# A change to a kernel

A Trainium2 kernel in Tile for eight cores. Each change is traced through the code before it is run; then its result is given, and at the end why.

## The inputs

From the reference program:

~~~python
kernel_name = 'mk_hybrid_d1_jaxref_r8_c76305'
~~~

The reference program's inputs, by name, type and shape, before any split over the cores:

~~~text
L0_attn_a_x: bfloat16 [4, 1024, 128]
L0_attn_a_Wq: bfloat16 [128, 128]
L0_attn_a_bq: bfloat16 [128]
L0_attn_a_Wk: bfloat16 [128, 128]
L0_attn_a_bk: bfloat16 [128]
L0_attn_a_Wv: bfloat16 [128, 128]
L0_attn_a_bv: bfloat16 [128]
L0_attn_a_Wo: bfloat16 [128, 128]
L0_attn_a_bo: bfloat16 [128]
L0_attn_a_layerscale: bfloat16 [128]
L0_attn_b_Wq: bfloat16 [128, 1024]
L0_attn_b_Wk: bfloat16 [128, 1024]
L0_attn_b_Wv: bfloat16 [128, 1024]
L0_attn_b_Wo: bfloat16 [1024, 128]
L0_ffn_ln_g: bfloat16 [128]
L0_ffn_ln_b: bfloat16 [128]
L0_ffn_router_w: bfloat16 [128, 8]
L0_ffn_eg: bfloat16 [8, 128]
L0_ffn_eb: bfloat16 [8, 128]
L0_ffn_W1: bfloat16 [8, 128, 512]
L0_ffn_b1: bfloat16 [8, 512]
L0_ffn_W2: bfloat16 [8, 128, 512]
L0_ffn_b2: bfloat16 [8, 512]
L0_ffn_Wo: bfloat16 [8, 512, 128]
L0_ffn_bo: bfloat16 [8, 128]
~~~

## The kernel

This version passes the check below.

~~~python
import math
import concourse.bass as bass
import concourse.tile as tile
import concourse.dve_ops as dops
from concourse import mybir
F32 = mybir.dt.float32
BF = mybir.dt.bfloat16
FP16 = mybir.dt.float16
ALU = mybir.AluOpType
ACT = mybir.ActivationFunctionType
AX = mybir.AxisListType
PSUM = bass.MemoryType.PSUM
EPS = 1e-5
def input_shard_spec():
    return {"L0_attn_a_x": (("core_a", "core_b"), None, None)}
class K:
    pass
def rsqrt(nc, c, out, var, n):
    nc.vector.tensor_scalar(out, var, EPS, None, ALU.add)
    nc.gpsimd.tensor_tensor(out, out, c.nhalf[:, 0:n], ALU.pow)
def stats(nc, pool, src, n, tag):
    st = pool.tile([128, n, 6], F32, name=f"st_{tag}", tag=f"st_{tag}")
    mv = pool.tile([128, n, 2], F32, name=f"mv_{tag}", tag=f"mv_{tag}")
    for i in range(n):
        nc.vector.bn_stats(st[:, i, :], src(i))
    for i in range(n):
        nc.vector.bn_aggr(mv[:, i, :], st[:, i, :])
    return mv
def ln_stats(nc, c, pool, src, n, tag):
    mv = stats(nc, pool, src, n, tag)
    rs = pool.tile([128, n], F32, name=f"rs_{tag}", tag=f"rs_{tag}")
    rsqrt(nc, c, rs[:], mv[:, :, 1], n)
    return mv, rs
def eye(nc, t, n=128):
    nc.gpsimd.memset(t, 0.0)
    nc.gpsimd.affine_select(out=t, in_=t, compare_op=ALU.not_equal, fill=1.0,
                            base=0, pattern=[[-1, n]], channel_multiplier=1)
def consts(nc, c, pool):
    c.idh = pool.tile([128, 128], FP16, name="idh")
    eye(nc, c.idh[:])
    c.cen = pool.tile([128, 128], FP16, name="cen")
    nc.vector.tensor_scalar(c.cen[:], c.idh[:], 1.0 / 128, None, ALU.subtract)
    c.nhalf = pool.tile([128, 16], F32, name="nhalf")
    nc.vector.memset(c.nhalf[:], -0.5)
    c.one = pool.tile([128, 16], F32, name="one")
    nc.vector.memset(c.one[:], 1.0)
    c.onesb = pool.tile([128, 128], BF, name="onesb")
    nc.vector.memset(c.onesb[:], 1.0)
def consts2(nc, c, pool):
    c.idb = pool.tile([128, 128], BF, name="idb")
    nc.gpsimd.tensor_copy(c.idb[:], c.idh[:])
    c.id32 = pool.tile([128, 128], F32, name="id32")
    nc.gpsimd.tensor_copy(c.id32[:], c.idh[:])
    c.ind = pool.tile([128, 16], BF, name="ind")
    nc.gpsimd.memset(c.ind[:], 1.0)
    nc.gpsimd.affine_select(out=c.ind[:], in_=c.ind[:], compare_op=ALU.is_ge, fill=0.0,
                            base=7, pattern=[[8, 16]], channel_multiplier=-1)
    c.m0 = pool.tile([128, 8, 16], F32, name="m0")
    nc.gpsimd.memset(c.m0[:], 1.0)
    nc.gpsimd.memset(c.m0[:, :, 0:1], 0.0)
    c.rr, c.d1 = [], []
    for k in range(2):
        c.rr.append(pool.tile([128, 8, 16], F32, name=f"rr{k}"))
        c.d1.append(pool.tile([128, 8, 16], F32, name=f"d1{k}"))
        nc.gpsimd.memset(c.rr[k][:], 0.0)
        nc.gpsimd.memset(c.d1[k][:], 0.0)
    c.sel = pool.tile([128, 8, 128], BF, name="sel")
    nc.gpsimd.tensor_copy(c.sel[:].rearrange("p g (j r) -> p (g j) r", r=8), c.idb[:, :, None].to_broadcast([128, 128, 8]))
def attn_a(tc, nc, c, ins, par, g):
    P = "L0_attn_a_"
    x = ins[P + "x"]
    with tc.tile_pool(name="aa", bufs=1) as p, tc.tile_pool(name="aaps", bufs=1, space=PSUM) as pp:
        xb = p.tile([128, 8, 128], BF, name="xb")
        W4 = p.tile([128, 4, 128], BF, name="W4")
        nc.sync.dma_start(out=xb[:, 0:4, :], in_=x[0, bass.ds(par * 512, 512), :].rearrange("(p i) d -> p i d", i=4))
        for j, n in enumerate(("Wq", "Wk", "Wv", "Wo")):
            nc.scalar.dma_start(out=W4[:, j, :], in_=ins[P + n][:, :])
        nc.sync.dma_start(out=xb[:, 4:8, :], in_=x[0, bass.ds((1 - par) * 512, 512), :].rearrange("(p i) d -> p i d", i=4))
        bcol = p.tile([128, 5], BF, name="bcol")
        for j, n in enumerate(("bq", "bk", "bv", "bo", "layerscale")):
            nc.sync.dma_start(out=bcol[:, j:j + 1], in_=ins[P + n][:, None])
        c.load_rest()
        sg = p.tile([128, 1], F32, name="sg")
        nc.scalar.activation(sg[:], c.one[:, 0:1], ACT.Sqrt)
        epst = p.tile([128, 1], F32, name="epst")
        nc.vector.memset(epst[:], EPS)
        nlog = p.tile([128, 1], F32, name="nlog")
        nc.vector.memset(nlog[:], -math.log(1024.0))
        ws = p.tile([128, 3], F32, name="ws")
        nc.vector.tensor_reduce(ws[:], W4[:, 0:3, :], AX.X, ALU.add)
        cv = p.tile([128, 3], F32, name="cv")
        nc.vector.tensor_sub(cv[:], bcol[:, 0:3], ws[:])
        nc.vector.tensor_scalar(cv[:], cv[:], 1.0 / 128, None, ALU.mult)
        b32 = p.tile([128, 2], F32, name="b32")
        nc.vector.tensor_copy(b32[:], bcol[:, 3:5])
        Wc = p.tile([128, 4, 128], FP16, name="Wc")
        for j in range(3):
            nc.vector.tensor_scalar(Wc[:, j, :], W4[:, j, :], cv[:, j:j + 1], None, ALU.add)
        nc.gpsimd.tensor_scalar(Wc[:, 3, :], W4[:, 3, :], b32[:, 1:2], None, ALU.mult)
        wps = pp.tile([128, 4, 128], F32, name="wps", tag="t2")
        for j in range(4):
            nc.tensor.matmul(wps[:, j, :], Wc[:, j, :], c.cen[:] if j < 2 else c.idh[:], start=True, stop=True)
        WT = p.tile([128, 4, 128], FP16, name="WT")
        nc.scalar.copy(WT[:], wps[:])
        st = p.tile([128, 8, 6], F32, name="st")
        mv = p.tile([128, 8, 2], F32, name="mv")
        rs = p.tile([128, 8], F32, name="rs")
        xn = p.tile([128, 8, 128], FP16, name="xn")
        xnT = p.tile([128, 8, 128], FP16, name="xnT")
        for h in range(2):
            for i in range(4 * h, 4 * h + 4):
                nc.vector.bn_stats(st[:, i, :], xb[:, i, :])
            for i in range(4 * h, 4 * h + 4):
                nc.vector.bn_aggr(mv[:, i, :], st[:, i, :])
            r = rs[:, 4 * h:4 * h + 4]
            nc.scalar.activation(r, mv[:, 4 * h:4 * h + 4, 1], ACT.Sqrt, bias=epst[:])
            nc.vector.reciprocal(r, r)
            for i in range(4 * h, 4 * h + 4):
                nc.vector.tensor_scalar(xn[:, i, :], xb[:, i, :], mv[:, i, 0:1], rs[:, i:i + 1], ALU.subtract, ALU.mult)
            tp = pp.tile([128, 4, 128], FP16, name="tp", tag=("t", "w2")[h])
            for i in range(4):
                nc.tensor.transpose(tp[:, i, :], xn[:, 4 * h + i, :], c.idh[:])
            nc.scalar.activation(xnT[:, 4 * h:4 * h + 4, :], tp[:], ACT.Identity, bias=c.one[:, 0:1])
        nc.scalar.activation(sg[:], rs[:, 4:5], ACT.Sigmoid)
        consts2(nc, c, g)
        dbo = p.tile([128, 128], FP16, name="dbo")
        nc.gpsimd.tensor_scalar(dbo[:], c.idh[:], b32[:, 0:1], b32[:, 1:2], ALU.mult, ALU.mult)
        qk = p.tile([128, 3, 512], FP16, name="qk")
        sq = p.tile([128, 3, 512], BF, name="sq")
        qps = pp.tile([128, 4, 128], F32, name="qps", tag="w", bufs=2)
        for i in range(4):
            nc.tensor.matmul(qps[:, i, :], xnT[:, i, :], WT[:, 0, :], start=True, stop=True)
        qt = p.tile([128, 4, 128], FP16, name="qt")
        nc.scalar.copy(qt[:], qps[:])
        qmv, qv = ln_stats(nc, c, p, lambda i: qps[:, i, :], 4, "q")
        qdg = p.tile([128, 4, 128], FP16, name="qdg")
        for i in range(4):
            nc.vector.tensor_scalar(qdg[:, i, :], c.idh[:], qv[:, i:i + 1], None, ALU.mult)
        v = p.tile([128, 8, 128], BF, name="v")
        kv = pp.tile([128, 8], F32, name="kv", tag="w3")
        rks = [p.tile([128, 4], F32, name=f"rk{h}") for h in range(2)]
        for h in range(2):
            kps = pp.tile([128, 512], F32, name="kps", tag="w", bufs=2)
            nc.tensor.matmul(kps[:], WT[:, 1, :], xnT[:, 4 * h:4 * h + 4, :], start=True, stop=True)
            nc.scalar.activation(sq[:, 1 + h, :], kps[:], ACT.Square)
            nc.vector.tensor_copy(qk[:, 1 + h, :], kps[:])
            for i in range(4):
                nc.tensor.matmul(kv[:, 4 * h + i:4 * h + i + 1], sq[:, 1 + h, i * 128:(i + 1) * 128], c.onesb[:, 0:1], start=True, stop=True)
            r = rks[h][:]
            nc.vector.tensor_scalar(r, kv[:, 4 * h:4 * h + 4], 128.0 * EPS, None, ALU.add)
            nc.gpsimd.tensor_tensor(r, r, c.nhalf[:, 0:4], ALU.pow)
        qT = pp.tile([128, 4, 128], F32, name="qT", tag="w2")
        for i in range(4):
            nc.tensor.matmul(qT[:, i, :], qt[:, i, :], qdg[:, i, :], start=True, stop=True)
        nc.vector.tensor_copy(qk[:, 0, :].rearrange("p (a b) -> p a b", a=4), qT[:])
        for h in range(2):
            vp = pp.tile([128, 4, 128], F32, name="vp", tag="t2")
            for i in range(4):
                nc.tensor.matmul(vp[:, i, :], xnT[:, 4 * h + i, :], WT[:, 2, :], start=True, stop=True)
            nc.scalar.copy(v[:, 4 * h:4 * h + 4, :], vp[:])
        at = p.tile([128, 8, 512], BF, name="at")
        oT = pp.tile([128, 512], F32, name="oT", tag="w2")
        bps = pp.tile([128, 128], F32, name="bps", tag="w3")
        nc.tensor.matmul(bps[:], c.onesb[:], dbo[:], start=True, stop=True)
        nc.vector.tensor_tensor(c.x1[:], xb[:, 0:4, :], bps[:, None, :].to_broadcast([128, 4, 128]), ALU.add)
        for k in range(8):
            s = pp.tile([128, 512], F32, name="s", tag="w", bufs=2)
            nc.tensor.matmul(s[:], qk[:, 1 + k // 4, (k % 4) * 128:(k % 4) * 128 + 128], qk[:, 0, :], start=True, stop=True)
            nc.scalar.activation(at[:, k, :], s[:], ACT.Sigmoid, bias=nlog[:], scale=rks[k // 4][:, k % 4:k % 4 + 1])
            nc.tensor.matmul(oT[:], v[:, k, :], at[:, k, :], start=(k == 0), stop=(k == 7))
        oTs = p.tile([128, 4, 128], BF, name="oTs")
        nc.vector.tensor_copy(oTs[:].rearrange("p a b -> p (a b)"), oT[:])
        pr = pp.tile([128, 4, 128], F32, name="pr", tag="t2")
        for i in range(4):
            nc.tensor.matmul(pr[:, i, :], oTs[:, i, :], WT[:, 3, :], start=True, stop=True)
        nc.vector.tensor_add(c.x1[:], c.x1[:], pr[:])
def ffn_dma(nc, c, ins, p, praw):
    P = "L0_ffn_"
    c.W1 = praw.tile([128, 8, 512], BF, name="W1")
    c.W2 = praw.tile([128, 8, 512], BF, name="W2")
    c.Wo = p.tile([128, 8, 4, 128], BF, name="Wo")
    c.e16 = p.tile([16, 128], BF, name="e16")
    nc.sync.dma_start(out=c.e16[0:8, :], in_=ins[P + "eg"][:, :])
    nc.sync.dma_start(out=c.e16[8:16, :], in_=ins[P + "eb"][:, :])
    c.b12 = p.tile([128, 2, 512], BF, name="b12")
    nc.vector.memset(c.b12[:], 0.0)
    nc.sync.dma_start(out=c.b12[0:8, 0, :], in_=ins[P + "b1"][:, :])
    nc.sync.dma_start(out=c.b12[0:8, 1, :], in_=ins[P + "b2"][:, :])
    for h in range(4):
        for t, n in ((c.W2, "W2"), (c.W1, "W1")):
            nc.sync.dma_start(out=t[:, 2 * h:2 * h + 2, :], in_=ins[P + n][2 * h:2 * h + 2].rearrange("e d h -> d e h"))
        if h == 0:
            c.rwb = p.tile([128, 8], BF, name="rwb")
            nc.sync.dma_start(out=c.rwb[:], in_=ins[P + "router_w"][:, :])
            c.gb = p.tile([1, 256], BF, name="gb")
            nc.sync.dma_start(out=c.gb[:, 0:128], in_=ins[P + "ln_g"][None, :])
            nc.sync.dma_start(out=c.gb[:, 128:256], in_=ins[P + "ln_b"][None, :])
    c.bo = p.tile([128, 128], BF, name="bo")
    nc.vector.memset(c.bo[:], 0.0)
    nc.sync.dma_start(out=c.bo[0:8, :], in_=ins[P + "bo"][:, :])
    for h in range(4):
        nc.sync.dma_start(out=c.Wo[:, 2 * h:2 * h + 2], in_=ins[P + "Wo"][2 * h:2 * h + 2].rearrange("e (p c) d -> p e c d", c=4))
def ffn_prep(nc, c, p, pp):
    c.rw = p.tile([128, 8], F32, name="rw")
    nc.gpsimd.tensor_copy(c.rw[:], c.rwb[:])
    c.lngb = p.tile([128, 2, 128], F32, name="lngb")
    gp = pp.tile([128, 256], F32, name="g", tag="h", bufs=6)
    nc.tensor.matmul(gp[:], c.onesb[0:1, :], c.gb[:], start=True, stop=True)
    nc.scalar.copy(c.lngb[:].rearrange("p a b -> p (a b)"), gp[:])
    t = pp.tile([128, 16], BF, name="tpe", tag="h", bufs=6)
    nc.tensor.transpose(t[:], c.e16[:], c.idb[0:16, 0:16])
    c.eT = p.tile([128, 16], F32, name="eT")
    nc.scalar.copy(c.eT[:], t[:])
    c.dT = p.tile([128, 8], F32, name="dT")
    nc.gpsimd.tensor_sub(c.dT[:], c.eT[:, 8:16], c.eT[:, 0:8])
    nc.gpsimd.tensor_scalar(c.dT[:], c.dT[:], 1.0 / 128, None, ALU.mult)
    c.b12s = p.tile([128, 2, 512], BF, name="b12s")
    nc.vector.tensor_scalar(c.b12s[:], c.b12[:], 1.0 / 128, None, ALU.mult)
    c.Wf = p.tile([128, 8, 2, 512], FP16, name="Wf")
def fold_weights(nc, c, p, pp):
    A = p.tile([128, 8, 128], FP16, name="A")
    for e in range(8):
        nc.gpsimd.tensor_scalar(A[:, e, :], c.idh[:], c.eT[:, e:e + 1], c.dT[:, e:e + 1], ALU.mult, ALU.add)
    for e in range(8):
        for j, W in ((1, c.W2), (0, c.W1)):
            w = pp.tile([128, 512], F32, name="wf", tag="h", bufs=6)
            nc.tensor.matmul(w[:], A[:, e, :], W[:, e, :], start=True, stop=False)
            nc.tensor.matmul(w[:], c.idb[:, e:e + 1].to_broadcast([128, 128]), c.b12s[:, j, :], start=False, stop=True)
            nc.scalar.copy(c.Wf[:, e, j, :], w[:])
def ffn(tc, nc, c, xin, xout, n, g):
    with tc.tile_pool(name=f"ff{n}", bufs=1) as p, tc.tile_pool(name=f"ffp{n}", bufs=1, space=PSUM) as pp:
        if n == 0:
            ffn_prep(nc, c, g, pp)
        mv = stats(nc, p, lambda i: xin[:, i, :], 4, "f0")
        r2 = p.tile([128, 4], F32, name="r2")
        nc.vector.tensor_scalar(r2[:], mv[:, :, 1], 1.0 + EPS, EPS * EPS, ALU.mult, ALU.add)
        nc.gpsimd.tensor_tensor(r2[:], r2[:], c.nhalf[:, 0:4], ALU.pow)
        xf = p.tile([128, 4, 128], F32, name="xf")
        for i in range(4):
            nc.vector.tensor_scalar(xf[:, i, :], xin[:, i, :], mv[:, i, 0:1], r2[:, i:i + 1], ALU.subtract, ALU.mult)
        nc.vector.tensor_mul(xf[:], xf[:], c.lngb[:, 0:1, :].to_broadcast([128, 4, 128]))
        nc.vector.tensor_add(xf[:], xf[:], c.lngb[:, 1:2, :].to_broadcast([128, 4, 128]))
        mv3, rs3 = ln_stats(nc, c, p, lambda i: xf[:, i, :], 4, "f3")
        xh = p.tile([128, 4, 128], FP16, name="xh")
        for i in range(4):
            nc.vector.tensor_scalar(xh[:, i, :], xf[:, i, :], mv3[:, i, 0:1], rs3[:, i:i + 1], ALU.subtract, ALU.mult)
        tp2 = pp.tile([128, 4, 128], FP16, name="tp2", tag="acc")
        for i in range(4):
            nc.tensor.transpose(tp2[:, i, :], xh[:, i, :], c.idh[:])
        xT = p.tile([128, 512], FP16, name="xT")
        nc.scalar.activation(xT[:].rearrange("p (a b) -> p a b", a=4), tp2[:], ACT.Identity, bias=c.one[:, 0:1])
        tp = pp.tile([128, 4, 128], F32, name="tp", tag="y")
        for i in range(4):
            nc.tensor.transpose(tp[:, i, :], xf[:, i, :], c.id32[:])
        xfT = p.tile([128, 4, 128], F32, name="xfT")
        nc.scalar.copy(xfT[:], tp[:])
        lgp = pp.tile([128, 4, 8], F32, name="lgp", tag="y")
        for i in range(4):
            nc.tensor.matmul(lgp[:, i, :], xfT[:, i, :], c.rw[:], start=True, stop=True)
        lg = p.tile([128, 4, 8], F32, name="lg")
        nc.vector.tensor_copy(lg[:], lgp[:])
        top = p.tile([128, 4, 8], F32, name="top")
        for i in range(4):
            nc.vector.max(top[:, i, :], lg[:, i, :])
        th = p.tile([128, 4], F32, name="th")
        g2 = p.tile([128, 4], F32, name="g2")
        nc.vector.tensor_sub(g2[:], top[:, :, 0], top[:, :, 1])
        nc.scalar.activation(th[:], g2[:], ACT.Tanh, scale=0.5)
        nc.vector.tensor_scalar(g2[:], th[:], -0.5, 0.5, ALU.mult, ALU.add)
        gate = p.tile([128, 4, 8], F32, name="gate")
        m1 = p.tile([128, 4, 8], F32, name="m1")
        bc = lambda t: t.to_broadcast([128, 4, 8])
        nc.vector.tensor_tensor(gate[:], lg[:], bc(top[:, :, 1:2]), ALU.is_ge)
        nc.vector.tensor_tensor(m1[:], lg[:], bc(top[:, :, 0:1]), ALU.is_ge)
        nc.vector.tensor_tensor(gate[:], gate[:], bc(g2[:, :, None]), ALU.mult)
        nc.vector.tensor_tensor(m1[:], m1[:], bc(th[:, :, None]), ALU.mult)
        nc.vector.tensor_add(gate[:], gate[:], m1[:])
        dg = p.tile([128, 8, 4, 128], FP16, name="dg")
        for e in range(8):
            nc.gpsimd.tensor_tensor(dg[:, e], c.idh[:, None, :].to_broadcast([128, 4, 128]),
                                    gate[:, :, e:e + 1].to_broadcast([128, 4, 128]), ALU.mult)
        if n == 0:
            fold_weights(nc, c, p, pp)
        acc = pp.tile([128, 4, 128], F32, name="acc", tag="acc")
        def second(e, hd):
            y = pp.tile([128, 4, 128], F32, name="y", tag="y")
            nc.tensor.matmul(y[:], c.idb[:, e:e + 1].to_broadcast([128, 128]), c.bo[:, None, :].to_broadcast([128, 4, 128]), start=True, stop=False, skip_group_check=True)
            for i in range(4):
                for k in range(4):
                    nc.tensor.matmul(y[:, i, :], hd[:, k, i * 128:(i + 1) * 128], c.Wo[:, e, k, :], start=False, stop=(k == 3), skip_group_check=True)
            yc = p.tile([128, 4, 128], FP16, name="yc", tag="yc", bufs=2)
            nc.vector.tensor_scalar(yc[:], y[:], 10000.0, -10000.0, ALU.min, ALU.max)
            return yc
        def gated(e, yc):
            for i in range(4):
                nc.tensor.matmul(acc[:, i, :], dg[:, e, i, :], yc[:, i, :], start=(e == 0 and i == 0), stop=(e == 7), skip_group_check=True)
        def layer1(st, j):
            e, kk = st // 2, st % 2
            ts = []
            for k in range(2):
                t = pp.tile([128, 512], F32, name=f"h{j}", tag="h", bufs=6)
                nc.tensor.matmul(t[:], c.Wf[:, e, j, :].rearrange("p (q k) -> p k q", k=4)[:, 2 * kk + k, :], xT[:], start=True, stop=True)
                ts.append(t)
            return ts
        def clipped(h2):
            cr = p.tile([128, 2, 512], FP16, name="cr", tag="cr", bufs=2)
            for k in range(2):
                nc.scalar.copy(cr[:, k, :], h2[k][:])
            cl = p.tile([128, 2, 512], FP16, name="cl", tag="cl", bufs=3)
            nc.vector.tensor_scalar(cl[:], cr[:], 20.0, -20.0, ALU.min, ALU.max)
            return cl
        cl = clipped(layer1(0, 1))
        hd, phd, yc = None, None, None
        for st in range(16):
            e, kk = st // 2, st % 2
            if kk == 0:
                phd, hd = hd, p.tile([128, 4, 512], FP16, name="hd", tag="hd", bufs=3)
            sl = p.tile([128, 2, 512], FP16, name="sl", tag="sl", bufs=3)
            nc.scalar.activation(sl[:], cl[:], ACT.Silu)
            if st < 15:
                cl = clipped(layer1(st + 1, 1))
            h1 = layer1(st, 0)
            for k in range(2):
                nc.vector.custom_op(dops.TENSOR_MUL_SAT, out=hd[:, 2 * kk + k, :], in0=h1[k][:], in1=sl[:, k, :], s0=10000.0, s1=-10000.0)
            if phd is not None:
                if kk == 0:
                    yc = second(e - 1, phd)
                else:
                    gated(e - 1, yc)
        prev = hd
        gated(7, second(7, prev))
        nc.vector.tensor_add(xout[:], xin[:], acc[:])
def weights_of(nc, c, pw, Mv, rL, rr, d1, tmp):
    nc.vector.tensor_tensor(rr[:, :, 0:15], Mv[:, :, 0:15], rL[:, :, 0:15], ALU.mult)
    nc.vector.tensor_copy(d1[:, :, 15], rL[:, :, 15])
    nc.vector.tensor_tensor_scan(tmp[:, ::-1], rr[:].rearrange("p a b -> p (a b)")[:, ::-1],
                                 d1[:].rearrange("p a b -> p (a b)")[:, ::-1], 0.0, ALU.mult, ALU.add)
def flash(tc, nc, c, p, KT, QT, V, oT, stat):
    ET = mybir.EngineType
    with tc.tile_pool(name="abw", bufs=1) as pw, tc.tile_pool(name="abp1", bufs=1, space=PSUM) as pp, \
            tc.manual_schedule(engines={ET.PE, ET.Activation, ET.DVE, ET.Pool}):
        st = {}
        def S(i, t):
            if i >= 8:
                return
            if t == 0:
                st[i] = K()
                st[i].E = pw.tile([128, 2, 8, 512], BF, name="E", tag="E", bufs=3)
            s = pp.tile([128, 2, 512], F32, name="s", tag="s", bufs=2)
            for h in range(2):
                nc.tensor.matmul(s[:, h, :], KT[64 * h:64 * h + 64, i, t * 128:(t + 1) * 128],
                                 QT[64 * h:64 * h + 64, i, :], start=True, stop=True)
            st[i].s = getattr(st[i], "s", {})
            st[i].s[t] = s
        def ex(i, t):
            nc.scalar.activation(st[i].E[:, :, t, :], st[i].s[t][:], ACT.Exp, scale=0.125)
        def Lsum(i, t):
            k = st[i]
            if t == 0:
                k.L = pp.tile([128, 8, 16], F32, name="L", tag="L")
            for h in range(2):
                for q in range(4):
                    nc.tensor.matmul(k.L[:, 4 * h + q, :], k.E[:, h, t, q * 128:(q + 1) * 128], c.ind[:],
                                     start=(t == 0 and h == 0 and q == 0), stop=(t == 7), skip_group_check=True)
        def mx(i, t):
            k = st[i]
            if t == 1:
                k.m = pw.tile([128, 2, 512], BF, name="m", tag="m", bufs=2)
                nc.vector.tensor_tensor(k.m[:], k.E[:, :, 0, :], k.E[:, :, 1, :], ALU.max)
            elif t > 1:
                nc.vector.tensor_tensor(k.m[:], k.m[:], k.E[:, :, t, :], ALU.max)
        def recL(k):
            k.rL = pw.tile([128, 8, 16], F32, name="rL", tag="rL", bufs=2)
            nc.vector.reciprocal(k.rL[:], k.L[:])
        def tpm(k):
            k.tp = pp.tile([128, 8, 128], BF, name="tpm", tag="x", bufs=2)
            for g in range(8):
                nc.tensor.transpose(k.tp[:, g, :], k.m[:, g // 4, (g % 4) * 128:(g % 4) * 128 + 128], c.idb[:])
        def runmax(i, k):
            bm = pw.tile([128, 128], F32, name="bm", tag="bm", bufs=2)
            nc.vector.tensor_reduce(bm[:], k.tp[:].rearrange("q g (j r) -> q (g j) r", r=8), AX.X, ALU.max)
            k.M = pw.tile([128, 8, 16], F32, name="M", tag="M", bufs=2)
            nc.vector.tensor_tensor_scan(k.M[:].rearrange("p a b -> p (a b)"), c.m0[:].rearrange("p a b -> p (a b)"), bm[:], 0.0, ALU.mult, ALU.max)
            nc.gpsimd.tensor_copy(stat[:, i, :, 0], k.M[:, :, 0])
            nc.gpsimd.tensor_copy(stat[:, i, :, 1], k.M[:, :, 15])
        def wts(i, k):
            k.w = pw.tile([128, 128], BF, name="w", tag="w", bufs=2)
            weights_of(nc, c, pw, k.M, k.rL, c.rr[i % 2], c.d1[i % 2], k.w)
        def wtr(k):
            k.wtp = pp.tile([128, 128], BF, name="wtp", tag="x", bufs=2)
            nc.tensor.transpose(k.wtp[:], k.w[:], c.idb[:])
        def wTc(k):
            k.wT = pw.tile([128, 128], BF, name="wT", tag="wT", bufs=2)
            nc.scalar.copy(k.wT[:], k.wtp[:])
        def expand(k, h):
            wp = pp.tile([128, 4, 128], F32, name="wp", tag="x", bufs=2)
            for q in range(4):
                nc.tensor.matmul(wp[:, q, :], c.sel[:, 4 * h + q, :], k.wT[:], start=True, stop=True)
            k.wp = getattr(k, "wp", {})
            k.wp[h] = wp
        def wcopy(k, h):
            if h == 0:
                k.wsb = pw.tile([128, 2, 512], BF, name="wsb", tag="wsb", bufs=2)
            nc.scalar.copy(k.wsb[:, h], k.wp[h][:].rearrange("p a b -> p (a b)"))
        def mul(k, t, eng):
            k.P = getattr(k, "P", {})
            d = eng is nc.vector
            k.P[t] = pw.tile([128, 2, 512], FP16, name="PD" if d else "PP", tag="PD" if d else "PP", bufs=6 if d else 5)
            eng.tensor_tensor(k.P[t][:], k.E[:, :, t], k.wsb[:], ALU.mult)
        def PV(i, t):
            k = st[i]
            n = getattr(k, "n", 0)
            if n == 0:
                k.o = pp.tile([128, 512], F32, name="ops", tag="o")
            for h in range(2):
                nc.tensor.matmul(k.o[64 * h:64 * h + 64, :], V[:, t, (2 * i + h) * 64:(2 * i + h + 1) * 64], k.P[t][:, h],
                                 start=(n == 0), stop=(n == 7))
            k.n = n + 1
        def outT(i):
            nc.scalar.copy(oT[:, i, :], st[i].o[:])
        nD = {6: 6, 7: 6}
        mulD = {8: {1: [0], 2: [1], 3: [2], 4: [3], 5: [4], 6: [5]}, 9: {0: [0, 1, 2, 3, 4, 5]}}
        pvs = {8: {2: [0], 3: [1, 6], 4: [2], 5: [3, 7], 6: [4], 7: [5]}, 9: {0: [0, 1], 1: [2, 3], 2: [4, 5], 3: [6, 7]}}
        mulD0 = {3: [0], 4: [1], 5: [2], 6: [3]}
        pvs0 = {3: [4], 4: [0], 5: [5, 1], 6: [2], 7: [3, 6]}
        S(0, 0)
        for i in range(10):
            for t in range(8):
                if t < 7:
                    S(i, t + 1)
                else:
                    S(i + 1, 0)
                if i < 8:
                    ex(i, t)
                a, b = st.get(i - 1), st.get(i - 2)
                if i >= 3 and i - 3 < 6 and t == 1:
                    PV(i - 3, 7)
                if i >= 3 and i - 3 < 6 and t == 2:
                    outT(i - 3)
                if i == 9 and t == 0:
                    outT(6)
                if a is not None:
                    if t == 0:
                        Lsum(i - 1, 7)
                        mx(i - 1, 7)
                        recL(a)
                    if t == 1:
                        tpm(a)
                        runmax(i - 1, a)
                if i < 8 and t >= 2:
                    if t == 2:
                        Lsum(i, 0)
                    Lsum(i, t - 1)
                    mx(i, t - 1)
                if b is not None:
                    for tt in mulD.get(i, mulD0).get(t, ()):
                        mul(b, tt, nc.vector)
                if a is not None:
                    if t == 2:
                        wts(i - 1, a)
                    if t == 4:
                        wtr(a)
                        wTc(a)
                    if t == 5:
                        expand(a, 0)
                        wcopy(a, 0)
                    if t == 6:
                        expand(a, 1)
                        wcopy(a, 1)
                    if t == 7:
                        for tt in range(nD.get(i - 1, 4), 8):
                            mul(a, tt, nc.gpsimd)
                if b is not None:
                    for tt in pvs.get(i, pvs0).get(t, ()):
                        PV(i - 2, tt)
        outT(7)
def flash_shifted(tc, nc, c, p, KT, QT, V, oT):
    with tc.tile_pool(name="abw2", bufs=1) as pw, tc.tile_pool(name="abp3", bufs=1, space=PSUM) as pp:
        for i in range(8):
            def scores(t, last):
                s = pp.tile([128, 2, 512], F32, name="s2", tag="s")
                for h in range(2):
                    nc.tensor.matmul(s[:, h, :], KT[64 * h:64 * h + 64, i, t * 128:(t + 1) * 128],
                                     QT[64 * h:64 * h + 64, i, :], start=True, stop=last, skip_group_check=True)
                return s
            mx = pw.tile([128, 2, 512], F32, name="mx2", tag="mx")
            for t in range(8):
                s = scores(t, True)
                if t == 0:
                    nc.vector.tensor_copy(mx[:], s[:])
                else:
                    nc.vector.tensor_tensor(mx[:], mx[:], s[:], ALU.max)
            mq = pw.tile([128, 8], F32, name="mq", tag="mq")
            for g in range(8):
                tp = pp.tile([128, 128], F32, name="tpf", tag="x")
                nc.tensor.transpose(tp[:], mx[:, g // 4, (g % 4) * 128:(g % 4) * 128 + 128], c.id32[:])
                nc.vector.tensor_reduce(mq[:, g:g + 1], tp[:], AX.X, ALU.max)
            mb = pw.tile([128, 8], BF, name="mb", tag="mb")
            nc.vector.tensor_scalar(mb[:], mq[:], -1.0, None, ALU.mult)
            mt = pp.tile([8, 128], BF, name="mt", tag="x")
            nc.tensor.transpose(mt[:], mb[:], c.idb[:])
            mT = pw.tile([8, 128], BF, name="mT", tag="mT")
            nc.vector.tensor_copy(mT[:], mt[:])
            E = pw.tile([128, 2, 8, 512], BF, name="E2", tag="E")
            for t in range(8):
                s = scores(t, False)
                for g in range(8):
                    nc.tensor.matmul(s[:, g // 4, (g % 4) * 128:(g % 4) * 128 + 128], c.idb[0:8, g:g + 1].to_broadcast([8, 128]), mT[:],
                                     start=False, stop=True, skip_group_check=True)
                nc.scalar.activation(E[:, :, t, :], s[:], ACT.Exp, scale=0.125)
            L = pp.tile([128, 8, 16], F32, name="L2", tag="L")
            for h in range(2):
                for q in range(4):
                    for t in range(8):
                        nc.tensor.matmul(L[:, 4 * h + q, :], E[:, h, t, q * 128:(q + 1) * 128], c.ind[:], start=(t == 0), stop=(t == 7))
            m = pw.tile([128, 2, 512], BF, name="m2", tag="m")
            nc.vector.tensor_tensor(m[:], E[:, :, 0, :], E[:, :, 1, :], ALU.max)
            for t in range(2, 8):
                nc.vector.tensor_tensor(m[:], m[:], E[:, :, t, :], ALU.max)
            tp = pp.tile([128, 8, 128], BF, name="tpm2", tag="x")
            for g in range(8):
                nc.tensor.transpose(tp[:, g, :], m[:, g // 4, (g % 4) * 128:(g % 4) * 128 + 128], c.idb[:])
            bm = pw.tile([128, 128], F32, name="bm2", tag="bm")
            nc.vector.tensor_reduce(bm[:], tp[:].rearrange("q g (j r) -> q (g j) r", r=8), AX.X, ALU.max)
            M = pw.tile([128, 8, 16], F32, name="M2", tag="M")
            nc.vector.tensor_tensor_scan(M[:].rearrange("p a b -> p (a b)"), c.m0[:].rearrange("p a b -> p (a b)"), bm[:], 0.0, ALU.mult, ALU.max)
            rL = pw.tile([128, 8, 16], F32, name="rL2", tag="rL")
            nc.vector.tensor_scalar(rL[:], L[:], 1e-30, None, ALU.max)
            nc.vector.reciprocal(rL[:], rL[:])
            w = pw.tile([128, 128], BF, name="w2", tag="w")
            weights_of(nc, c, pw, M, rL, c.rr[0], c.d1[0], w)
            wtp = pp.tile([128, 128], BF, name="wtp2", tag="x")
            nc.tensor.transpose(wtp[:], w[:], c.idb[:])
            wT = pw.tile([128, 128], BF, name="wT2", tag="wT")
            nc.vector.tensor_copy(wT[:], wtp[:])
            o = pp.tile([128, 512], F32, name="o2", tag="o")
            Pm = pw.tile([128, 2, 8, 512], FP16, name="Pm2", tag="Pm")
            for h in range(2):
                wp = pp.tile([128, 4, 128], F32, name="wp2", tag="x")
                for q in range(4):
                    nc.tensor.matmul(wp[:, q, :], c.sel[:, 4 * h + q, :], wT[:], start=True, stop=True)
                wsb = pw.tile([128, 512], BF, name="wsb2", tag="wsb")
                nc.vector.tensor_copy(wsb[:], wp[:].rearrange("p a b -> p (a b)"))
                nc.vector.tensor_tensor(Pm[:, h], E[:, h], wsb[:, None, :].to_broadcast([128, 8, 512]), ALU.mult)
                for t in range(8):
                    nc.tensor.matmul(o[64 * h:64 * h + 64, :], V[:, t, (2 * i + h) * 64:(2 * i + h + 1) * 64], Pm[:, h, t, :], start=(t == 0), stop=(t == 7))
            nc.vector.tensor_copy(oT[:, i, :], o[:])
def attn_b(tc, nc, c, ins, p, xin, xout):
    P = "L0_attn_b_"
    if True:
        Wq = c.Wqkv[:, 0]
        Wk = c.Wqkv[:, 1]
        Wv = c.Wqkv[:, 2]
        KT = p.tile([128, 8, 1024], FP16, name="KT")
        QT = p.tile([128, 8, 512], FP16, name="QT")
        V = p.tile([128, 8, 1024], FP16, name="V")
        with tc.tile_pool(name="ab0", bufs=1) as p0, tc.tile_pool(name="abp0", bufs=1, space=PSUM) as pp:
            gath = p0.tile([128, 8, 512], FP16, name="gath")
            xT = p0.tile([128, 512], FP16, name="xTb")
            xo = p0.tile([128, 2, 512], FP16, name="xo")
            mv, rs = ln_stats(nc, c, p, lambda i: xin[:, i, :], 4, "b0")
            xh = p0.tile([128, 4, 128], FP16, name="xhb")
            for i in range(4):
                nc.vector.tensor_scalar(xh[:, i, :], xin[:, i, :], mv[:, i, 0:1], rs[:, i:i + 1], ALU.subtract, ALU.mult)
            tp = pp.tile([128, 4, 128], FP16, name="tpx", tag="t")
            for i in range(4):
                nc.tensor.transpose(tp[:, i, :], xh[:, i, :], c.idh[:])
            qx = p0.tile([128, 512], FP16, name="qx")
            nc.scalar.copy(qx[:].rearrange("p (a b) -> p a b", a=4), tp[:])
            for i in range(4):
                nc.vector.tensor_copy(xT[:].rearrange("d (i m j r) -> d i j m r", i=4, m=2, j=8)[:, i],
                                      tp[:, i, :].rearrange("d (j m r) -> d j m r", j=8, m=2))
            with tc.collective(replica_groups=[list(range(8))], shared_outs=[gath[:]], sems=1) as cc:
                (recv,) = cc.sems
                inc = cc.remote_dma_broadcast_einops(gath[:], xT[:], remote_sem=recv, repeat="R p f -> S p R f")
                cc.wait_inc(recv, inc, acquire=[gath[:]])
            nc.sync.dma_start(out=xo[:], in_=gath[:, bass.ds(c.bat * 2, 2), :])
            xp = p0.tile([128, 8, 128], FP16, name="xp")
            for hb in range(2):
                nc.vector.tensor_copy(xp[:, :, hb * 64:(hb + 1) * 64], xo[:, hb, :].rearrange("d (t s) -> d t s", t=8))
            ev = [0]
            def evac(out, in_):
                ev[0] += 1
                (nc.scalar.copy if ev[0] % 2 else nc.vector.tensor_copy)(out, in_)
            for h2 in range(4):
                ps = pp.tile([128, 2, 512], F32, name="qp", tag="qp", bufs=3)
                for k in range(2):
                    hp = 2 * h2 + k
                    nc.tensor.matmul(ps[:, k, :], Wq[:, hp * 128:(hp + 1) * 128], qx[:], start=True, stop=True)
                evac(QT[:, 2 * h2:2 * h2 + 2, :], ps[:])
            for hp in range(8):
                ps = pp.tile([128, 2, 512], F32, name="kp", tag="qp", bufs=3)
                for hb in range(2):
                    nc.tensor.matmul(ps[:, hb, :], Wk[:, hp * 128:(hp + 1) * 128], xp[:, 4 * hb:4 * hb + 4, :], start=True, stop=True)
                evac(KT[:, hp, :].rearrange("p (a b) -> p a b", a=2), ps[:])
            for t in range(8):
                ps = pp.tile([128, 2, 512], F32, name="vp", tag="qp", bufs=3)
                for hb in range(2):
                    nc.tensor.matmul(ps[:, hb, :], xp[:, t, :], Wv[:, hb * 512:(hb + 1) * 512], start=True, stop=True)
                evac(V[:, t, :].rearrange("p (a b) -> p a b", a=2), ps[:])
        oT = p.tile([128, 8, 512], FP16, name="oT")
        stat = p.tile([128, 8, 8, 2], F32, name="stat")
        flag = p.tile([1, 1], mybir.dt.int32, name="flag")
        flash(tc, nc, c, p, KT, QT, V, oT, stat)
        with tc.tile_pool(name="abf", bufs=1, space=PSUM) as pp:
            ok = p.tile([128, 2], F32, name="ok")
            nc.vector.tensor_reduce(ok[:, 0:1], stat[:, :, :, 0].rearrange("p a b -> p (a b)"), AX.X, ALU.min)
            nc.vector.tensor_reduce(ok[:, 1:2], stat[:, :, :, 1].rearrange("p a b -> p (a b)"), AX.X, ALU.max)
            okb = p.tile([128, 2], BF, name="okb")
            nc.vector.tensor_scalar(okb[:, 0:1], ok[:, 0:1], 1e-20, None, ALU.is_ge)
            nc.vector.tensor_scalar(okb[:, 1:2], ok[:, 1:2], 1e20, None, ALU.is_le)
            fp = pp.tile([1, 2], F32, name="fp")
            nc.tensor.matmul(fp[:], c.onesb[:, 0:1], okb[:], start=True, stop=True)
            fs = p.tile([1, 1], F32, name="fs")
            nc.vector.tensor_reduce(fs[:], fp[:], AX.X, ALU.min)
            nc.vector.tensor_scalar(flag[:], fs[:], 127.5, None, ALU.is_lt)
        out_proj(tc, nc, c, oT, xin, xout)
    def redo():
        flash_shifted(tc, nc, c, p, KT, QT, V, oT)
        out_proj(tc, nc, c, oT, xin, xout)
    return flag, redo
def out_proj(tc, nc, c, oT, xin, xout):
    with tc.tile_pool(name="abp2", bufs=1, space=PSUM) as pp:
        y = pp.tile([128, 4, 128], F32, name="yb")
        for i in range(4):
            for hp in range(8):
                nc.tensor.matmul(y[:, i, :], oT[:, hp, i * 128:(i + 1) * 128], c.Wob[:, hp, :], start=(hp == 0), stop=(hp == 7))
        nc.vector.tensor_add(xout[:], xin[:], y[:])
def kernel(tc, ins, outs):
    nc = tc.nc
    c = K()
    out = outs[0]
    pid = nc.partition_id()
    par = pid % 2
    c.bat = pid // 2
    with tc.tile_pool(name="glob", bufs=1) as g:
        consts(nc, c, g)
        c.x1 = g.tile([128, 4, 128], F32, name="x1")
        c.x2 = g.tile([128, 4, 128], F32, name="x2")
        c.Wqkv = g.tile([128, 3, 1024], BF, name="Wqkv")
        c.Wob = g.tile([128, 8, 128], BF, name="Wob")
        with tc.tile_pool(name="raw", bufs=1) as praw:
            def load_rest():
                ffn_dma(nc, c, ins, g, praw)
                for j, n in enumerate(("Wq", "Wk", "Wv")):
                    nc.sync.dma_start(out=c.Wqkv[:, j, :], in_=ins["L0_attn_b_" + n][:, :])
                nc.sync.dma_start(out=c.Wob[:], in_=ins["L0_attn_b_Wo"][:, :].rearrange("(a p) d -> p a d", p=128))
            c.load_rest = load_rest
            attn_a(tc, nc, c, ins, par, g)
            ffn(tc, nc, c, c.x1, c.x2, 0, g)
        c.x3 = g.tile([128, 4, 128], F32, name="x3")
        with tc.tile_pool(name="ab", bufs=1) as p:
            flag, redo = attn_b(tc, nc, c, ins, p, c.x2, c.x1)
            ffn(tc, nc, c, c.x1, c.x3, 1, g)
            fv = nc.values_load(flag[0:1, 0:1], min_val=0, max_val=1)
            with tc.If(fv > 0):
                redo()
                ffn(tc, nc, c, c.x1, c.x3, 2, g)
        with tc.tile_pool(name="fin", bufs=1) as p:
            mine = p.tile([128, 512], BF, name="mine")
            nc.vector.tensor_copy(mine[:], c.x3[:].rearrange("p a b -> p (a b)"))
            every = p.tile([128, 8, 512], BF, name="every")
            with tc.collective(replica_groups=[list(range(8))], shared_outs=[every[:]], sems=1) as cc:
                (recv,) = cc.sems
                inc = cc.remote_dma_broadcast_einops(every[:], mine[:], remote_sem=recv, repeat="R p f -> S p R f")
                cc.wait_inc(recv, inc, acquire=[every[:]])
            ov = out[:, :, :].rearrange("b s d -> (b s) d").rearrange("(r p i) d -> p r (i d)", r=8, p=128)
            nc.sync.dma_start(out=ov, in_=every[:])
~~~

## The check

Each version is built for the chip and then run in the instruction-level simulator with its race detector on. The run must end, and the outputs must be finite and agree with the reference within bounds. A version can fail by a data race, a semaphore race, a deadlock, NaN or inf, wrong values, a read of memory that it has not written, or a refusal by the build. The simulator fills memory that was never written with NaN and refuses most reads of bytes that still belong to an earlier tile. Tile gives a tile its slot at its first write; tiles of one tag take their slots in the order in which the code first writes them, while other ready work may be reordered; a deadlock over slots is found when the kernel is built.

## Change 1, to the kernel above

~~~diff
--- before.py
+++ after.py
@@ -3,6 +3,7 @@
 import concourse.tile as tile
 import concourse.dve_ops as dops
 from concourse import mybir
+from concourse.hw_specs import get_activation_tables
 F32 = mybir.dt.float32
 BF = mybir.dt.bfloat16
 FP16 = mybir.dt.float16
@@ -11,6 +12,7 @@
 AX = mybir.AxisListType
 PSUM = bass.MemoryType.PSUM
 EPS = 1e-5
+LN_EXP_SET = list(get_activation_tables("TRN2")).index("natural_log_exp_and_others")
 def input_shard_spec():
     return {"L0_attn_a_x": (("core_a", "core_b"), None, None)}
 class K:
@@ -229,6 +231,8 @@
             nc.scalar.copy(c.Wf[:, e, j, :], w[:])
 def ffn(tc, nc, c, xin, xout, n, g):
     with tc.tile_pool(name=f"ff{n}", bufs=1) as p, tc.tile_pool(name=f"ffp{n}", bufs=1, space=PSUM) as pp:
+        warm = p.tile([128, 1], F32, name="warm")
+        nc.scalar.activation(warm[:], c.one[:, 0:1], ACT.Silu)
         if n == 0:
             ffn_prep(nc, c, g, pp)
         mv = stats(nc, p, lambda i: xin[:, i, :], 4, "f0")
@@ -330,11 +334,13 @@
         prev = hd
         gated(7, second(7, prev))
         nc.vector.tensor_add(xout[:], xin[:], acc[:])
-def weights_of(nc, c, pw, Mv, rL, rr, d1, tmp):
-    nc.vector.tensor_tensor(rr[:, :, 0:15], Mv[:, :, 0:15], rL[:, :, 0:15], ALU.mult)
-    nc.vector.tensor_copy(d1[:, :, 15], rL[:, :, 15])
-    nc.vector.tensor_tensor_scan(tmp[:, ::-1], rr[:].rearrange("p a b -> p (a b)")[:, ::-1],
-                                 d1[:].rearrange("p a b -> p (a b)")[:, ::-1], 0.0, ALU.mult, ALU.add)
+def weights_of(nc, c, Mv, rL, rr, d1, tmp, part=None):
+    if part != 1:
+        nc.vector.tensor_copy(d1[:, :, 15], rL[:, :, 15])
+        nc.vector.tensor_tensor(rr[:, :, 0:15], Mv[:, :, 0:15], rL[:, :, 0:15], ALU.mult)
+    if part != 0:
+        nc.vector.tensor_tensor_scan(tmp[:, ::-1], rr[:].rearrange("p a b -> p (a b)")[:, ::-1],
+                                     d1[:].rearrange("p a b -> p (a b)")[:, ::-1], 0.0, ALU.mult, ALU.add)
 def flash(tc, nc, c, p, KT, QT, V, oT, stat):
     ET = mybir.EngineType
     with tc.tile_pool(name="abw", bufs=1) as pw, tc.tile_pool(name="abp1", bufs=1, space=PSUM) as pp, \
@@ -369,23 +375,29 @@
                 nc.vector.tensor_tensor(k.m[:], k.E[:, :, 0, :], k.E[:, :, 1, :], ALU.max)
             elif t > 1:
                 nc.vector.tensor_tensor(k.m[:], k.m[:], k.E[:, :, t, :], ALU.max)
-        def recL(k):
-            k.rL = pw.tile([128, 8, 16], F32, name="rL", tag="rL", bufs=2)
-            nc.vector.reciprocal(k.rL[:], k.L[:])
         def tpm(k):
             k.tp = pp.tile([128, 8, 128], BF, name="tpm", tag="x", bufs=2)
             for g in range(8):
                 nc.tensor.transpose(k.tp[:, g, :], k.m[:, g // 4, (g % 4) * 128:(g % 4) * 128 + 128], c.idb[:])
+        def recL(k, part):
+            if part == 0:
+                k.lL = pw.tile([128, 8, 16], F32, name="lL", tag="lL", bufs=2)
+                nc.scalar.activation(k.lL[:], k.L[:], ACT.Ln)
+            else:
+                k.rL = pw.tile([128, 8, 16], F32, name="rL", tag="rL", bufs=2)
+                nc.scalar.activation(k.rL[:], k.lL[:], ACT.Exp, scale=-1.0)
+        def blkmax(k):
+            k.bm = pw.tile([128, 128], F32, name="bm", tag="bm", bufs=2)
+            nc.vector.tensor_reduce(k.bm[:], k.tp[:].rearrange("q g (j r) -> q (g j) r", r=8), AX.X, ALU.max)
         def runmax(i, k):
-            bm = pw.tile([128, 128], F32, name="bm", tag="bm", bufs=2)
-            nc.vector.tensor_reduce(bm[:], k.tp[:].rearrange("q g (j r) -> q (g j) r", r=8), AX.X, ALU.max)
             k.M = pw.tile([128, 8, 16], F32, name="M", tag="M", bufs=2)
-            nc.vector.tensor_tensor_scan(k.M[:].rearrange("p a b -> p (a b)"), c.m0[:].rearrange("p a b -> p (a b)"), bm[:], 0.0, ALU.mult, ALU.max)
+            nc.vector.tensor_tensor_scan(k.M[:].rearrange("p a b -> p (a b)"), c.m0[:].rearrange("p a b -> p (a b)"), k.bm[:], 0.0, ALU.mult, ALU.max)
             nc.gpsimd.tensor_copy(stat[:, i, :, 0], k.M[:, :, 0])
             nc.gpsimd.tensor_copy(stat[:, i, :, 1], k.M[:, :, 15])
-        def wts(i, k):
-            k.w = pw.tile([128, 128], BF, name="w", tag="w", bufs=2)
-            weights_of(nc, c, pw, k.M, k.rL, c.rr[i % 2], c.d1[i % 2], k.w)
+        def wts(i, k, part):
+            if part == 0:
+                k.w = pw.tile([128, 128], BF, name="w", tag="w", bufs=2)
+            weights_of(nc, c, k.M, k.rL, c.rr[i % 2], c.d1[i % 2], k.w, part)
         def wtr(k):
             k.wtp = pp.tile([128, 128], BF, name="wtp", tag="x", bufs=2)
             nc.tensor.transpose(k.wtp[:], k.w[:], c.idb[:])
@@ -419,10 +431,12 @@
         def outT(i):
             nc.scalar.copy(oT[:, i, :], st[i].o[:])
         nD = {6: 6, 7: 6}
-        mulD = {8: {1: [0], 2: [1], 3: [2], 4: [3], 5: [4], 6: [5]}, 9: {0: [0, 1, 2, 3, 4, 5]}}
-        pvs = {8: {2: [0], 3: [1, 6], 4: [2], 5: [3, 7], 6: [4], 7: [5]}, 9: {0: [0, 1], 1: [2, 3], 2: [4, 5], 3: [6, 7]}}
-        mulD0 = {3: [0], 4: [1], 5: [2], 6: [3]}
-        pvs0 = {3: [4], 4: [0], 5: [5, 1], 6: [2], 7: [3, 6]}
+        mulD = {8: {0: [0], 1: [1], 2: [2], 3: [3], 4: [4], 5: [5]}, 9: {0: [0, 1, 2, 3, 4, 5]}}
+        pvs = {8: {4: [0, 1], 5: [2, 6], 6: [3, 4], 7: [5, 7]}, 9: {0: [0, 1], 1: [2, 3], 2: [4, 5], 3: [6, 7]}}
+        mulD0 = {0: [0], 2: [1], 4: [2], 5: [3]}
+        pvs0 = {4: [4], 5: [0], 6: [1, 5], 7: [2]}
+        late = {0: 3, 1: 6, 2: 7}
+        nc.scalar.add_instruction(mybir.InstLoadActFuncSet(name=nc.get_next_instruction_name(), act_func_set_id=LN_EXP_SET, ins=[], outs=[]))
         S(0, 0)
         for i in range(10):
             for t in range(8):
@@ -433,39 +447,52 @@
                 if i < 8:
                     ex(i, t)
                 a, b = st.get(i - 1), st.get(i - 2)
-                if i >= 3 and i - 3 < 6 and t == 1:
-                    PV(i - 3, 7)
-                if i >= 3 and i - 3 < 6 and t == 2:
-                    outT(i - 3)
+                muls = mulD.get(i, mulD0).get(t, ()) if b is not None else ()
+                if 3 <= i < 9:
+                    if t in late:
+                        PV(i - 3, late[t])
+                    if t == 3:
+                        outT(i - 3)
                 if i == 9 and t == 0:
                     outT(6)
+                if i < 8 and t >= 3:
+                    if t == 3:
+                        Lsum(i, 0)
+                        Lsum(i, 1)
+                    Lsum(i, t - 1)
+                    mx(i, t - 1)
                 if a is not None:
                     if t == 0:
                         Lsum(i - 1, 7)
                         mx(i - 1, 7)
-                        recL(a)
+                    if t in (1, 2):
+                        recL(a, t - 1)
                     if t == 1:
                         tpm(a)
+                        if i == 8:
+                            mul(b, 1, nc.vector)
+                        blkmax(a)
+                        if i < 8:
+                            mx(i, 1)
+                    if t == 2:
                         runmax(i - 1, a)
-                if i < 8 and t >= 2:
-                    if t == 2:
-                        Lsum(i, 0)
-                    Lsum(i, t - 1)
-                    mx(i, t - 1)
-                if b is not None:
-                    for tt in mulD.get(i, mulD0).get(t, ()):
+                    if t == 3:
+                        wts(i - 1, a, 1)
+                elif t == 2 and i < 8:
+                    mx(i, 1)
+                for tt in muls:
+                    if not (i == 8 and t == 1):
                         mul(b, tt, nc.vector)
                 if a is not None:
                     if t == 2:
-                        wts(i - 1, a)
-                    if t == 4:
+                        wts(i - 1, a, 0)
+                    if t == 5:
                         wtr(a)
                         wTc(a)
-                    if t == 5:
+                    if t == 6:
                         expand(a, 0)
+                        expand(a, 1)
                         wcopy(a, 0)
-                    if t == 6:
-                        expand(a, 1)
                         wcopy(a, 1)
                     if t == 7:
                         for tt in range(nD.get(i - 1, 4), 8):
@@ -528,7 +555,7 @@
             nc.vector.tensor_scalar(rL[:], L[:], 1e-30, None, ALU.max)
             nc.vector.reciprocal(rL[:], rL[:])
             w = pw.tile([128, 128], BF, name="w2", tag="w")
-            weights_of(nc, c, pw, M, rL, c.rr[0], c.d1[0], w)
+            weights_of(nc, c, M, rL, c.rr[0], c.d1[0], w)
             wtp = pp.tile([128, 128], BF, name="wtp2", tag="x")
             nc.tensor.transpose(wtp[:], w[:], c.idb[:])
             wT = pw.tile([128, 128], BF, name="wT2", tag="wT")
~~~

### Trace

1. Hunks in order.
 - Import of `get_activation_tables`, and `LN_EXP_SET`, an integer index.
 - `ffn`: a tile `warm` [128,1] F32 and one Silu of `c.one`.
 - `weights_of`: loses `pw`, gains `part`; the `d1` copy moves before the `rr` product, and the scan becomes separable.
 - `flash` helpers: `recL` becomes Ln, then Exp(-x), through new tag `lL` (512 B, bufs=2). `blkmax` splits from `runmax`, with `k.bm`. `wts` takes `part`.
 - Tables `mulD`, `pvs`, `mulD0`, `pvs0` change; `late` is new. A table load is added on the scalar queue.
 - Loop: late PVs, `Lsum`, `mx`, `wts`, `wtr` and `expand` move. Tags touched include s, L, x, o, E, m, PD, PP.
 - `flash_shifted`: call updated.

2. Names and arguments. `weights_of(nc, c, k.M, k.rL, c.rr[i % 2], c.d1[i % 2], k.w, part)` matches the new signature, and the shifted call leaves `part=None`, which takes both branches. With part 0 the copy and product run; with part 1 only the scan runs. The copy writes `d1[:, :, 15]` and the product `rr[:, :, 0:15]`, separate tiles, so their swap changes nothing. The remaining columns are zeroed in `consts2`.

3. `warm`: does it read unwritten bytes? `c.one` is filled in `consts`, and nothing reads `warm`. It adds a few bytes per partition, and its slot is free at pool exit.

4. Are all score tiles summed? In pair i, t=3 issues Lsum 0, 1, 2; t=4..7 issue 3..6; the next trip's t=0 issues 7. That is eight, with index 0 first, so `start=(t == 0 and h == 0 and q == 0)` still opens the bank once and no second start clears its bits midway. E slices 0..2 are written by `ex(i, t)` at t=0..2, before.

5. Tag L has one slot. L(i-1) receives its last matmul at trip i, t=0, and is read by `nc.scalar.activation(k.lL[:], k.L[:], ACT.Ln)` at t=1. L(i) is first written at t=3. PE waits there for an ACT instruction that needs only ex(i,1) before it and Lsum(i-1,7); both precede. No cycle.

6. Running max. For i=0, `a` is None, so the `elif t == 2 and i < 8` runs mx(0,1), which creates `m`; t=3 runs mx(0,2). For i=1..7, mx(i,1) runs at t=1 after ex(i,1). Then t=3..7 cover 2..6, and the next t=0 covers 7. `tpm(a)` at t=1 follows mx(i-1,7) at t=0. Tag m has two slots, so m(i) does not need the slot of m(i-1).

7. Trips 8 and 9. `S` returns for i>=8 before creating `st[8]`, so at i=9 `a` is None and b=st[7]. No name is missing.

8. Weight chain in trip i: t=1 Ln and blkmax; t=2 Exp to `rL`, runmax, then wts part 0 at the end of t=2; t=3 the scan; t=5 `wtr`, `wTc`; t=6 both expands, both copies; t=7 Pool products. Part 0 reads `k.M` and `k.rL`, both written earlier at t=2. The scan's first write of `w` precedes `wtr`. Tile supplies the waits between engines.

9. Tag x, two slots, order per trip: tpm, wtp, wp0, wp1. The question is whether issuing both expands before either copy starves the tag. wp0 takes the slot freed by blkmax; wp1 takes wtp's, freed by `wTc` at t=5. Neither needs a later copy. The next trip's tpm waits for wcopy(0), already queued. It closes. Banks: s 4, L 1, x 2, o 1, total 8, unchanged.

10. PV counts. Trip 2, pair 0: `pvs0` gives 4, 0, 1, 5, 2, then trip 3 `late` gives 3, 6, 7: eight. Trip 7's pair 5 finishes in trip 8, allowed by `3 <= i < 9`. Pair 6 in trip 8: 0,1,2,6,3,4,5,7, eight. Pair 7 in trip 9: eight.
 Products precede: product 3 at t=5, its PV in the next trip; at trip 8 product 1 is issued once, before blkmax, the later loop skipping it; product 5 at t=5, PV at t=7.

11. Tag o, one slot. Pair 0 ends with PV 7 at trip 3, t=2; `outT(0)` follows at t=3; pair 1 opens at t=4. At trip 9, `outT(6)` precedes PV(7,0). ACT waits for PE's t=2 work and PE for ACT's t=3 work, in that order only.

12. Tag PP, five slots, the tightest place. Pool writes four tiles per trip for pairs 0..5. The eighth, P(1,7) at trip 2, t=7, needs a third release: P(0,4) and P(0,5) go at t=4 and t=6, and P(0,6) only at trip 3, t=1. So Pool stalls for an instruction later in the code. Does PE need Pool's stalled work to reach it? Up to there PE issues PV(0,2), S, PV(0,3), Lsum(1,7), S(3,2), PV(0,6). Their operands are earlier products, and E(3) reuses E(0), whose last product is trip 2, t=5. S(3,2) needs ex(3,0), which needs that E slot. Nothing needs P(1,7). Pool's next work, the `stat` copies at trip 3, t=2, comes after. The pattern repeats through P(5,7) waiting on P(4,6). For pair 7, the last tile needs P(5,6) at trip 8, t=1. No cycle.

13. Tag PD, six slots, 24 tiles through pair 5. P(6,5) is the 30th and needs P(5,3) released, PV at trip 8, t=0; the product is at t=5. The six for pair 7 need pair 6's PVs, all in trip 8. It drains.

14. Other slots. `wsb` has two; wsb(a) at trip i replaces wsb(a-2), whose Pool products end by trip i-1, t=1. M, rL, lL, bm have two each with readers inside one trip.

15. Ln and Exp values. L is a cumulative sum of exponentials and includes at least eight positive terms, so Ln has a positive argument. The Trainium skill's ScalarE page on activation LUTs measures Exp errors of at most 165 ULP, far beneath bf16 rounding of `w`. ScalarE may read fp32 PSUM.

16. The explicit load. The same page names `natural_log_exp_and_others` as holding both functions, and says a load is normally placed before every activation needing one, so correctness does not hang on this line. Whether the builder accepts the constructor and the "TRN2" argument is not visible in the printed lines; it touches no memory, with `ins=[], outs=[]`.

17. Weighing. No lost term, unwritten read or slot cycle appears. The riskiest new access is Pool's P(i,7) waiting on a later PV; `late = {0: 3, 1: 6, 2: 7}` issues that PV ahead of any consumer of the stalled tile. Residual risk lies in the hand-made load instruction. The forecast is that the version should pass.

Verdict before the run: it passes the check (chance of passing: 82 in 100).

### Result

The version passed the check.

## Why change 1 passed

A near version deadlocked:

~~~text
concourse.bass_interp.DeadlockException: Deadlock detected!
Tile ops_2515 (needed by I-2516, InstMatmult from kernel.py::419) is waiting for a slot of tag 'o' of pool 'abp1' (bufs=1); all of that tag's slots are held by ops_2417.
If the tiles on a line above must be live at the same time, raise bufs= for their tag or give some of them another tag.
Core 0, ins I-2517, InstMatmult from kernel.py::419 deadlocked waiting for instruction I-2516, InstMatmult from kernel.py::419 to start in instruction I-2517
Core 0, ins I-2518, InstMatmult from kernel.py::419 deadlocked waiting for instruction I-2517, InstMatmult from kernel.py::419 to start in instruction I-2518
[cut]
~~~

From that version to this one (the hunks that bear on the fault; 8 others are left out):

~~~diff
--- before.py
+++ after.py
@@ -424,8 +433,9 @@
         nD = {6: 6, 7: 6}
         mulD = {8: {0: [0], 1: [1], 2: [2], 3: [3], 4: [4], 5: [5]}, 9: {0: [0, 1, 2, 3, 4, 5]}}
-        pvs = {8: {1: [0], 2: [1], 3: [2, 6], 4: [3], 5: [4, 7], 6: [5]}, 9: {0: [0, 1], 1: [2, 3], 2: [4, 5], 3: [6, 7]}}
+        pvs = {8: {4: [0, 1], 5: [2, 6], 6: [3, 4], 7: [5, 7]}, 9: {0: [0, 1], 1: [2, 3], 2: [4, 5], 3: [6, 7]}}
         mulD0 = {0: [0], 2: [1], 4: [2], 5: [3]}
         pvs0 = {4: [4], 5: [0], 6: [1, 5], 7: [2]}
         late = {0: 3, 1: 6, 2: 7}
+        nc.scalar.add_instruction(mybir.InstLoadActFuncSet(name=nc.get_next_instruction_name(), act_func_set_id=LN_EXP_SET, ins=[], outs=[]))
         S(0, 0)
         for i in range(10):
~~~

The one-slot accumulator tag `o` was the place most likely to break, at trip 8. Under `manual_schedule` for PE and Activation, the near version's `pvs[8]` began `{1: [0], 2: [1], ...`. PV(6,0) at t=1 opens pair 6's tile, and the sole slot belongs to pair 5. Pair 5 still needs PV(5,7) from `late = {0: 3, 1: 6, 2: 7}` at t=2 and `outT(i - 3)` at t=3. On PE's ordered queue PV(5,7) sits behind PV(6,0), so the slot is never freed.

The message matches: `ops_2515` waits for the slot of `o` held by `ops_2417`, at an InstMatmult, and further matmuls queue behind it. The message names no pair, but of the tables printed only the near version's row for trip 8 opens a pair before the previous pair's `outT`, so these tiles are pairs 6 and 5.

The passing version starts `pvs[8]` at `4: [0, 1]`, after outT(5) at t=3. Other trips open their pair at t=4 through `pvs0`, and at trip 9 `outT(6)` precedes PV(7,0). The Ln/Exp reciprocal does not bear on it.

The rule comes from the message: a `bufs=1` tile waits until the holder is released. The code supplies the order.

On a chip. No chip run of this version is shown, and a pass in the simulator leaves that open.

The trace in hindsight. Step 11 decided it, but it ran trips 3 and 9 and never placed pair 6's opening at trip 8, t=4; step 10 lists trip 8's PVs without comparing them with outT(5).

Step 12 is false where PE is said to issue "Lsum(1,7)" on the way to trip 3, t=1: `Lsum(i - 1, 7)` at i=3 is Lsum(2,7). Its conclusion stands.

Step 15 gives the page's measured 165 ULP without its range, [1,2); the page also computes 187 from the tables over [-10,10], which leaves the step's comparison with bf16 rounding standing.

Step 16 left the load instruction's acceptance open; the pass settles that, and the PP stall of step 12.

To carry over. When a hand-ordered schedule delays the last matmuls of one accumulator, check for every trip with its own table that the next tile of a `bufs=1` tag is first written after the previous tile's last matmul and its copy-out.
